# A change to a kernel

A Trainium2 kernel in raw Bass for eight cores. Each change is traced through the code before it is run; then its result is given, and at the end why.

## The inputs

From the reference program:

~~~python
kernel_name = 'mk_dlrm_tower_d1_rec_r8_9b49f5'
~~~

The reference program's inputs, by name, type and shape, before any split over the cores:

~~~text
dense_ctx: float32 [1024, 16]
ids: int32 [1024, 39]
tbl_0: float32 [1250, 16]
tbl_1: float32 [12500, 16]
tbl_2: float32 [1250, 16]
tbl_3: float32 [125000, 16]
tbl_4: float32 [12500, 16]
tbl_5: float32 [1000, 16]
tbl_6: float32 [12500, 16]
tbl_7: float32 [125000, 16]
tbl_8: float32 [1250, 16]
tbl_9: float32 [125000, 16]
tbl_10: float32 [1000, 16]
tbl_11: float32 [12500, 16]
tbl_12: float32 [1000, 16]
tbl_13: float32 [1250, 16]
tbl_14: float32 [125000, 16]
tbl_15: float32 [1250, 16]
tbl_16: float32 [12500, 16]
tbl_17: float32 [1000, 16]
tbl_18: float32 [125000, 16]
tbl_19: float32 [1250, 16]
tbl_20: float32 [1000, 16]
tbl_21: float32 [125000, 16]
tbl_22: float32 [125000, 16]
tbl_23: float32 [1000, 16]
tbl_24: float32 [125000, 16]
tbl_25: float32 [1000, 16]
tbl_26: float32 [12500, 16]
tbl_27: float32 [125000, 16]
tbl_28: float32 [125000, 16]
tbl_29: float32 [1000, 16]
tbl_30: float32 [12500, 16]
tbl_31: float32 [125000, 16]
tbl_32: float32 [1000, 16]
tbl_33: float32 [125000, 16]
tbl_34: float32 [12500, 16]
tbl_35: float32 [125000, 16]
tbl_36: float32 [12500, 16]
tbl_37: float32 [125000, 16]
tbl_38: float32 [1000, 16]
W_top1: float32 [400, 512]
b_top1: float32 [512]
W_top2: float32 [512, 256]
b_top2: float32 [256]
W_top3: float32 [256, 1]
L0_rec_f0: float32 [1521, 128]
L0_rec_f1: float32 [4992, 128]
L0_rec_f2: float32 [4992, 128]
~~~

## The kernel

This version passes the check below.

~~~python
from contextlib import ExitStack
import concourse.bass as bass
from concourse import mybir
ALU = mybir.AluOpType
ACT = mybir.ActivationFunctionType
AX = mybir.AxisListType
F32 = mybir.dt.float32
F32R = mybir.dt.float32r
I32 = mybir.dt.int32
CORES = 8
BATCH = 1024
ROWS = BATCH // CORES
P = 128
F = 39
D = 16
M = 128
CR = P // D
CHUNKS = ROWS // CR
BLOCKS = [[0], [1]] + [[c, c + 1] for c in range(2, CHUNKS - 2, 2)] + [[CHUNKS - 2], [CHUNKS - 1]]
NB = len(BLOCKS)
WIDEST = 2 * P
HID1, HID2 = 512, 256
H1T, H2T = HID1 // P, HID2 // P
SH = 3
L0 = 7
XP = F + 1
KR = SH * XP
COPIES = -(-(KR + SH * (L0 - 1)) // F)
PARTS = ((0, 3), (3, 6), (6, 7))
NP = len(PARTS)
FIELDS_AT_ONCE = {1: 13, 2: 8}
GATHERS = [-(-F // FIELDS_AT_ONCE[len(b)]) for b in BLOCKS]
GATHERS_BEFORE = 15
GATHERS_IN = [4, 3, 5, 5, 5, 5, 0, 0, 0, 0]
assert GATHERS_BEFORE + sum(GATHERS_IN) == sum(GATHERS) and len(GATHERS_IN) == NB
GATHER0 = [sum(GATHERS[:b]) for b in range(NB)]
FU = 4
GROUPS = -(-F // FU)
UNITS = [(b, c, g) for b in range(NB) for g in range(GROUPS) for c in BLOCKS[b]]
UNIT0 = [sum(GROUPS * len(x) for x in BLOCKS[:b]) for b in range(NB)]
UR = 5
PR = 8
AR = 2
W1_PIECES = [(0, 8), (8, 16), (16, 24), (24, 32), (32, 36), (36, F)]
HALF = P // 2
HR = CR // 2
WARM_FIRST, WARM_SECOND, WARM_NEXT, WARM_LAST = 4, 1, 1, 2
W1_BY_POOL = {13: (3,), 14: (4, 5)}
LATE_FROM, LATE_AT_ONCE = 5, 3
def fields_of(g):
    return min(FU, F - FU * g)
ALONE = {0: (1, 3, 5, 6, 8), 1: (1, 3, 5, 7, 9), CHUNKS - 2: (3, 5, 7, 8, 9), CHUNKS - 1: (3, 5, 7, 8)}
def on_vector(c, g):
    if g == 0:
        return False
    if c in ALONE:
        return g in ALONE[c]
    return c % 2 == 0
VECTOR = [u for u in UNITS if on_vector(*u[1:])]
VECTOR_OF = {c: [u for u in VECTOR if u[1] == c] for c in range(CHUNKS)}
SUMMED = [c for c in range(CHUNKS) if VECTOR_OF[c]]
SEEDS = [u for u in UNITS if u[1] in SUMMED and u[2] == 0]
POOLED = [u for u in UNITS if u not in VECTOR and u not in SEEDS]
POOLED_OF = {c: [u for u in POOLED if u[1] == c] for c in range(CHUNKS)}
BY_POOL = [c for c in range(CHUNKS) if POOLED_OF[c]]
LAST = CHUNKS - 1
MIXED = [c for c in BY_POOL if c in SUMMED]
JOINED = [c for c in MIXED if c < 2]
FOLDED = [c for c in BY_POOL if c not in MIXED or c in JOINED]
BY_VECTOR = [c for c in SUMMED if c not in JOINED]
MERGE_GROUPS = (4,)
MERGED = {(b, c, g): (b, c, g + 1) for b in range(2, NB) for c in BLOCKS[b][1:] for g in MERGE_GROUPS}
SUMMANDS_OF = {c: [u for u in POOLED_OF[c] if u not in MERGED and u != UNITS[-1]] for c in range(CHUNKS)}
ADDED = [u for u in POOLED if u in SUMMANDS_OF[u[1]][1:]]
def weighed(u, fields=None):
    at = VECTOR.index(u)
    return sum(fields_of(v[2]) for v in VECTOR[:at]) + (fields_of(u[2]) if fields is None else fields)
def additions(u):
    mine = SUMMANDS_OF[u[1]]
    return ADDED.index(mine[1] if u == mine[0] else u) + 1
def merges(b):
    return [u for u in MERGED if u[0] == b]
def width(b):
    return P * len(BLOCKS[b])
def row0(b):
    return CR * BLOCKS[b][0]
def gather_rows(b, i):
    at = FIELDS_AT_ONCE[len(BLOCKS[b])]
    return min(at, F - at * i) * CR * len(BLOCKS[b])
PE_TURN, PE_G, PE_L0 = 1, 9.5, (5, 6, 8)
DVE_Z, DVE_M0, DVE_SUMS = (0, 0.5, 1.5), 8, 8.5
POOL_JOIN = 0
ACT_COLS, ACT_M0, ACT_G = 1, 7.5, (9.5, 9.5)
FIRST_TURN, FIRST_M0, FIRST_DIAG = 3, (7, 8), 6
FIRST_Z, FIRST_L0 = (0, 0, 1), (5, 6, 7)
ACT_DIAG, MERGE_LATER = 6.5, 3
def place(b, tenths):
    return int(tenths * len(BLOCKS[b]) * GROUPS / 10)
def parts_at(b, tenths, first):
    return [t if b == 0 else place(b, t) for t in (first if b == 0 else tenths)]
def cin_tower(nc, a, out):
    with ExitStack() as ctx:
        def sb(name, shape, dt=F32):
            return ctx.enter_context(nc.sbuf_tensor(name, shape, dt))
        def ps(name, shape):
            return ctx.enter_context(nc.psum_tensor(name, shape, F32))
        def sem(name):
            return ctx.enter_context(nc.semaphore(name))
        w0 = sb("w0", [P, L0, M])
        w1_hi = sb("w1_hi", [P, F, M], F32R)
        w1_lo = sb("w1_lo", [P, F, M], F32R)
        w2 = sb("w2", [P, F, M])
        wt1 = sb("wt1", [P, 3, HID1])
        wt1_ctx = sb("wt1_ctx", [D, HID1])
        wt2 = sb("wt2", [P, H1T, HID2])
        wt3 = sb("wt3", [P, H2T])
        bt1 = sb("bt1", [P, H1T])
        bt2 = sb("bt2", [P, H2T])
        ident = sb("ident", [P, P])
        mask = sb("mask", [P, HR])
        ids = sb("ids", [P, 2, sum(GATHERS)], I32)
        at_row = sb("at_row", [P, sum(GATHERS)], I32)
        emb = sb("emb", [P, sum(GATHERS), D])
        ctx_t = sb("ctx_t", [D, ROWS])
        x_rot = sb("x_rot", [P, 2, L0 + 1, WIDEST])
        z = sb("z", [P, L0, WIDEST])
        m0_hi = sb("m0_hi", [P, 2, WIDEST], F32R)
        m0_lo = sb("m0_lo", [P, 2, WIDEST], F32R)
        x_cols = sb("x_cols", [P, CHUNKS, F])
        prod = sb("prod", [P, PR, FU, M])
        acc_p = sb("acc_p", [P, AR, FU, M])
        half = sb("half", [P, 2, M])
        acc_v = sb("acc_v", [P, AR, FU, M])
        m1 = sb("m1", [P, CHUNKS, M])
        x_diag = sb("x_diag", [P, CHUNKS, F + 1, HR])
        g2 = sb("g2", [P, F + 1, ROWS])
        sums0 = sb("sums0", [P, ROWS])
        sums2 = sb("sums2", [P, ROWS])
        h1 = sb("h1", [P, H1T, ROWS])
        h2 = sb("h2", [P, H2T, ROWS])
        y = sb("y", [1, ROWS])
        w1_in = g2[:, 0:F]
        w0_swapped = prod[:, 0:2].rearrange("p a f m -> p (a f) m")[:, 0:L0]
        u_ps = ps("u_ps", [P, UR, FU * M])
        m0_ps = ps("m0_ps", [P, 512])
        g_ps = [ps("g_ps_low", [P, 512]), ps("g_ps_high", [P, 512])]
        x_dram = [nc.dram_tensor(f"x_block{b}", (COPIES * F, CR * len(BLOCKS[b]), D), F32, kind="Internal").ap()
                  for b in range(NB)]
        s_ids = sem("s_ids")
        s_at_row = sem("s_at_row")
        s_gather = [sem(f"s_gather{col}") for col in range(sum(GATHERS))]
        s_stored = [sem(f"s_stored{b}") for b in range(NB)]
        s_x = [sem(f"s_x{b}") for b in range(NB)]
        s_x_rest = [sem(f"s_x_rest{b}") for b in range(NB)]
        s_w0_in = sem("s_w0_in")
        s_masks = sem("s_masks")
        s_w1_in = [sem(f"s_w1_in{p}") for p in range(len(W1_PIECES))]
        s_w0 = sem("s_w0")
        s_w1_hi = sem("s_w1_hi")
        s_w1_lo = [sem(f"s_w1_lo{p}") for p in range(len(W1_PIECES))]
        s_mask_field = sem("s_mask_field")
        s_late = sem("s_late")
        s_turned = sem("s_turned")
        s_cols = sem("s_cols")
        s_z = sem("s_z")
        s_l0 = sem("s_l0")
        s_m0_hi = sem("s_m0_hi")
        s_m0_lo = sem("s_m0_lo")
        s_sums0 = sem("s_sums0")
        s_u = sem("s_u")
        s_acc = sem("s_acc")
        s_prod = sem("s_prod")
        s_add = sem("s_add")
        s_merged = sem("s_merged")
        s_half = sem("s_half")
        s_fold = sem("s_fold")
        s_seed = sem("s_seed")
        s_join = sem("s_join")
        s_last = sem("s_last")
        s_sum_half = sem("s_sum_half")
        s_sum = sem("s_sum")
        s_diag = sem("s_diag")
        s_g = sem("s_g")
        s_g2 = sem("s_g2")
        s_l2 = sem("s_l2")
        s_z2 = sem("s_z2")
        s_h1_ps = sem("s_h1_ps")
        s_h1_act = sem("s_h1_act")
        s_h2_act = sem("s_h2_act")
        s_h1 = sem("s_h1")
        s_h2_ps = sem("s_h2_ps")
        s_h2 = sem("s_h2")
        s_y_ps = sem("s_y_ps")
        s_y = sem("s_y")
        s_out = sem("s_out")
        LATE = [*((w2[:, lo:hi], a["w2"][:, lo:hi]) for lo, hi in W1_PIECES),
                (wt1[:], a["wt1"]), (wt1_ctx[:], a["wt1_ctx"]), (wt2[:], a["wt2"]),
                (wt3[:], a["wt3"]), (bt1[:], a["bt1"]), (bt2[:], a["bt2"]), (ctx_t[:], a["ctx"])]
        assert len(LATE) <= LATE_AT_ONCE * (NB - LATE_FROM)
        def load_w1(eng, p):
            lo, hi = W1_PIECES[p]
            eng.dma_start(w1_in[:, lo:hi], a["w1"][:, lo:hi]).then_inc(s_w1_in[p], 16)
        def h1_bank(m):
            return (u_ps[:, (len(UNITS) - UR + m) % UR] if m else m0_ps)[:, 0:ROWS]
        def wait_m1(eng, c):
            if c in BY_VECTOR:
                eng.wait_ge(s_sum, BY_VECTOR.index(c) + 1)
            else:
                eng.wait_ge(s_fold, FOLDED.index(c) + 1)
        def wait_bank(eng, i):
            u = UNITS[i]
            if on_vector(*u[1:]):
                eng.wait_ge(s_acc, weighed(u))
            elif u in SEEDS:
                eng.wait_ge(s_seed, SEEDS.index(u) + 1)
            else:
                eng.wait_ge(s_prod, POOLED.index(u) + 1)
        block = ctx.enter_context(nc.Block())
        @block.sync
        def _(sp):
            def store_x(b):
                rows, at = CR * len(BLOCKS[b]), FIELDS_AT_ONCE[len(BLOCKS[b])]
                for i in range(GATHERS[b]):
                    n, col = gather_rows(b, i), GATHER0[b] + i
                    sp.wait_ge(s_gather[col], 16)
                    sp.dma_start(bass.AP(x_dram[b].tensor, at * i * rows * D, [[D, n], [F * rows * D, COPIES], [1, D]]),
                                 emb[0:n, col, :].unsqueeze(1).broadcast_to([n, COPIES, D])).then_inc(s_stored[b], 16)
            def load_x(b):
                sp.wait_ge(s_stored[b], 16 * GATHERS[b])
                if b >= 2:
                    sp.wait_ge(s_z, NP * (b - 1))
                    sp.wait_ge(s_turned, b - 1)
                n, slot = width(b), b % 2
                k1 = PARTS[0][1]
                for k, done in ((range(0, k1), s_x[b]), (None, s_x[b]), (range(k1, L0), s_x_rest[b])):
                    if k is None:
                        sp.dma_start(x_rot[0:KR, slot, L0, 0:n],
                                     bass.AP(x_dram[b].tensor, 0, [[0, SH], [n, XP], [1, n]])).then_inc(done, 16)
                    else:
                        sp.dma_start(x_rot[0:KR, slot, k.start:k.stop, 0:n],
                                     bass.AP(x_dram[b].tensor, SH * n * k.start, [[n, KR], [SH * n, len(k)], [1, n]]))\
                            .then_inc(done, 16)
            sp.dma_start(ids[:], a["ids"]).then_inc(s_ids, 16)
            store_x(0)
            sp.dma_start(w0_swapped[0:KR], a["w0_swapped"]).then_inc(s_w0_in, 16)
            for b in range(NB):
                load_x(b)
                if b == 1:
                    load_w1(sp, 4)
                    load_w1(sp, 5)
                if b >= LATE_FROM:
                    for dst, src in LATE[LATE_AT_ONCE * (b - LATE_FROM):LATE_AT_ONCE * (b - LATE_FROM + 1)]:
                        sp.dma_start(dst, src).then_inc(s_late, 16)
                if b + 1 < NB:
                    store_x(b + 1)
                if b == 0:
                    load_w1(sp, 3)
            sp.wait_ge(s_y, 1)
            sp.dma_start(out, y[:]).then_inc(s_out, 16)
            sp.wait_ge(s_out, 16)
        @block.gpsimd
        def _(pool):
            def gather(b, i):
                n, col = gather_rows(b, i), GATHER0[b] + i
                nc.gpsimd.indirect_dma_start(
                    emb[0:n, col, :], None, a["tables"],
                    bass.IndirectOffsetOnAxis(ap=at_row[0:n, col:col + 1], axis=0)).then_inc(s_gather[col], 16)
            def add(u):
                b, c, g = u
                n, nth = fields_of(g), SUMMANDS_OF[c].index(u)
                place_in = BY_POOL.index(c)
                slot = place_in % AR
                pool.wait_ge(s_prod, POOLED.index(u) + 1)
                for merged in (v for v in MERGED if MERGED[v] == u):
                    pool.wait_ge(s_merged, list(MERGED).index(merged) + 1)
                if nth == 1:
                    if place_in >= AR:
                        old = BY_POOL[place_in - AR]
                        if old in FOLDED:
                            pool.wait_ge(s_half, FOLDED.index(old) + 1)
                        else:
                            pool.wait_ge(s_join, MIXED.index(old) + 1)
                    before = prod[:, POOLED.index(SUMMANDS_OF[c][0]) % PR, 0:n]
                else:
                    pool.wait_ge(s_add, additions(SUMMANDS_OF[c][nth - 1]))
                    before = acc_p[:, slot, 0:n]
                nc.gpsimd.tensor_tensor(acc_p[:, slot, 0:n], before, prod[:, POOLED.index(u) % PR, 0:n], ALU.add)\
                    .then_inc(s_add, 1)
            def fold(c):
                nth, slot = FOLDED.index(c), BY_POOL.index(c) % AR
                pool.wait_ge(s_add, additions(SUMMANDS_OF[c][-1]))
                if c in JOINED:
                    pool.wait_ge(s_acc, weighed(VECTOR_OF[c][-1]))
                    nc.gpsimd.tensor_tensor(acc_p[:, slot], acc_p[:, slot], acc_v[:, SUMMED.index(c) % AR], ALU.add)\
                        .then_inc(s_join, 1)
                    pool.wait_ge(s_join, MIXED.index(c) + 1)
                if nth > 0:
                    pool.wait_ge(s_fold, nth)
                nc.gpsimd.tensor_tensor(half[:], acc_p[:, slot, 0:2], acc_p[:, slot, 2:4], ALU.add).then_inc(s_half, 1)
                pool.wait_ge(s_half, nth + 1)
                nc.gpsimd.tensor_tensor(m1[:, c], half[:, 0], half[:, 1], ALU.add).then_inc(s_fold, 1)
            def w1_low(p):
                lo, hi = W1_PIECES[p]
                pool.wait_ge(s_w1_hi, p + 1)
                nc.gpsimd.tensor_tensor(w1_lo[:, lo:hi], w1_in[:, lo:hi], w1_hi[:, lo:hi].bitcast(F32),
                                        ALU.subtract).then_inc(s_w1_lo[p], 1)
            pool.wait_ge(s_ids, 16)
            nc.gpsimd.tensor_tensor(at_row[:], ids[:, 0], ids[:, 1], ALU.add).then_inc(s_at_row, 1)
            pool.wait_ge(s_at_row, 1)
            todo = [(b, i) for b in range(NB) for i in range(GATHERS[b])]
            for n in range(GATHERS_BEFORE):
                gather(*todo.pop(0))
                for p in W1_BY_POOL.get(n, ()):
                    w1_low(p)
            for b in range(NB):
                mine = [u for u in POOLED if u[0] == b]
                for n, u in enumerate(mine):
                    if u in ADDED:
                        add(u)
                    share = GATHERS_IN[b]
                    for _ in range(share * (n + 1) // len(mine) - share * n // len(mine)):
                        gather(*todo.pop(0))
                    if u[1] in FOLDED and u[1] not in JOINED and u == POOLED_OF[u[1]][-1]:
                        fold(u[1])
                    if b > 0 and n == POOL_JOIN:
                        for c in BLOCKS[b - 1]:
                            if c in JOINED:
                                fold(c)
            assert not todo
        @block.scalar
        def _(act):
            def copy(dst, src, **kw):
                return nc.scalar.activation(dst, src, ACT.Copy, **kw)
            def move_cols(b):
                n, c0 = len(BLOCKS[b]), BLOCKS[b][0]
                act.wait_ge(s_turned, b + 1)
                copy(x_cols[:, c0:c0 + n, :], m0_ps[:, 0:F * n].rearrange("p (c f) -> p c f", f=F)).then_inc(s_cols, 1)
            def m0_high(b):
                act.wait_ge(s_l0, b + 1)
                if b >= 2:
                    act.wait_ge(s_u, UNIT0[b - 1])
                copy(m0_hi[:, b % 2, 0:width(b)], m0_ps[:, 0:width(b)]).then_inc(s_m0_hi, 1)
            def move_g(b, j):
                n = len(BLOCKS[b])
                act.wait_ge(s_g, 2 * b + j + 1)
                to = g2[:, :, row0(b):row0(b) + CR * n].rearrange("p f (c j r) -> p c j f r", j=2, r=HR)[:, :, j]
                copy(to, g_ps[j][:, 0:n * (F + 1) * HR].rearrange("p (c f r) -> p c f r", c=n, r=HR))\
                    .then_inc(s_g2, 1)
            def diagonal(b):
                cs = slice(BLOCKS[b][0], BLOCKS[b][-1] + 1)
                act.wait_ge(s_cols, b + 1)
                for r in range(HR):
                    copy(x_diag[:, cs, 0:F, r], x_cols[:, cs, :], scale=mask[:, r:r + 1]).then_inc(s_diag, 1)
            def weigh(u):
                b, c, g = u
                i = UNITS.index(u)
                act.wait_ge(s_cols, b + 1)
                if u in SEEDS:
                    nth = SEEDS.index(u)
                    to, done = acc_v[:, nth % AR], s_seed
                    if nth >= AR:
                        old = SUMMED[nth - AR]
                        if old in JOINED:
                            act.wait_ge(s_join, MIXED.index(old) + 1)
                        else:
                            act.wait_ge(s_sum, BY_VECTOR.index(old) + 1)
                else:
                    nth = POOLED.index(u)
                    to, done = prod[:, nth % PR], s_prod
                    if nth >= PR:
                        if POOLED[nth - PR] in MERGED:
                            act.wait_ge(s_merged, list(MERGED).index(POOLED[nth - PR]) + 1)
                        else:
                            act.wait_ge(s_add, additions(POOLED[nth - PR]))
                act.wait_ge(s_u, i + 1)
                for f in range(fields_of(g)):
                    last = copy(to[:, f], u_ps[:, i % UR, M * f:M * (f + 1)],
                                scale=x_cols[:, c, FU * g + f:FU * g + f + 1])
                last.then_inc(done, 1)
            def w1_high(p):
                lo, hi = W1_PIECES[p]
                act.wait_ge(s_w1_in[p], 16)
                copy(w1_hi[:, lo:hi], w1_in[:, lo:hi]).then_inc(s_w1_hi, 1)
            act.dma_start(w0[0:KR], a["w0"]).then_inc(s_w0_in, 16)
            act.dma_start(ident[:], a["ident"]).then_inc(s_masks, 16)
            act.dma_start(mask[:], a["mask"]).then_inc(s_masks, 16)
            load_w1(act, 0)
            load_w1(act, 1)
            act.wait_ge(s_w1_in[0], 16)
            load_w1(act, 2)
            w1_high(0)
            w1_high(1)
            w1_high(2)
            move_cols(0)
            m0_high(0)
            w1_high(3)
            act.wait_ge(s_masks, 32)
            for b in range(NB):
                for n, u in enumerate(x for x in UNITS if x[0] == b):
                    if b + 1 < NB:
                        if n == place(b, ACT_COLS):
                            move_cols(b + 1)
                        if n == (place(b, ACT_M0) if b > 0 else FIRST_M0[0]):
                            m0_high(b + 1)
                    if n == (FIRST_DIAG if b == 0 else place(b, ACT_DIAG) if b + 1 < NB else 0):
                        diagonal(b)
                    for j in range(2):
                        if 0 < b < NB - 2 and n == place(b, ACT_G[j]):
                            move_g(b - 1, j)
                    if u not in VECTOR:
                        weigh(u)
                    if b == 0 and n == 1:
                        w1_high(4)
                        w1_high(5)
            for b in range(NB - 3, NB):
                for j in range(2):
                    move_g(b, j)
            act.wait_ge(s_late, 16 * len(LATE))
            for m in range(1, H1T, 2):
                act.wait_ge(s_h1_ps, m + 1)
                nc.scalar.activation(h1[:, m], h1_bank(m), ACT.Relu, bias=bt1[:, m:m + 1]).then_inc(s_h1_act, 1)
            act.wait_ge(s_h2_ps, 2)
            nc.scalar.activation(h2[:, 1], g_ps[0][:, 0:ROWS], ACT.Relu, bias=bt2[:, 1:2]).then_inc(s_h2_act, 1)
        @block.vector
        def _(dve):
            def products(b, p):
                k0, k1 = PARTS[p]
                n, w = KR, width(b)
                if p == 0:
                    dve.wait_ge(s_x[b], 32)
                if p == 1:
                    dve.wait_ge(s_x_rest[b], 16)
                if b > 0:
                    dve.wait_ge(s_l0, b)
                nc.vector.tensor_tensor(
                    z[0:n, k0:k1, 0:w], x_rot[0:n, b % 2, k0:k1, 0:w],
                    x_rot[0:n, b % 2, L0:L0 + 1, 0:w].broadcast_to([n, k1 - k0, w]), ALU.mult).then_inc(s_z, 1)
            def m0_low(b):
                w = width(b)
                dve.wait_ge(s_m0_hi, b + 1)
                nc.vector.tensor_tensor(m0_lo[:, b % 2, 0:w], m0_ps[:, 0:w], m0_hi[:, b % 2, 0:w].bitcast(F32),
                                        ALU.subtract).then_inc(s_m0_lo, 1)
            def layer0_sums(b):
                nc.vector.tensor_reduce(sums0[:, row0(b):row0(b) + CR * len(BLOCKS[b])],
                                        m0_ps[:, 0:width(b)].rearrange("p (r d) -> p r d", d=D), AX.X, ALU.add)\
                    .then_inc(s_sums0, 1)
            def weigh(u):
                b, c, g = u
                i, slot = UNITS.index(u), SUMMED.index(c) % AR
                nth = VECTOR_OF[c].index(u)
                dve.wait_ge(s_cols, b + 1)
                if nth == 0:
                    dve.wait_ge(s_seed, SUMMED.index(c) + 1)
                dve.wait_ge(s_u, i + 1)
                for f in range(fields_of(g)):
                    acc = acc_v[:, slot, f]
                    if nth > 0:
                        dve.wait_ge(s_acc, weighed(VECTOR_OF[c][nth - 1], f + 1))
                    nc.vector.scalar_tensor_tensor(acc, u_ps[:, i % UR, M * f:M * (f + 1)],
                                                   x_cols[:, c, FU * g + f:FU * g + f + 1], acc, ALU.mult, ALU.add)\
                        .then_inc(s_acc, 1)
            def merge(u):
                one, other = POOLED.index(u), POOLED.index(MERGED[u])
                dve.wait_ge(s_prod, max(one, other) + 1)
                nc.vector.tensor_tensor(prod[:, other % PR], prod[:, one % PR], prod[:, other % PR], ALU.add)\
                    .then_inc(s_merged, 1)
            def join(c, upto):
                acc = acc_v[:, SUMMED.index(c) % AR]
                dve.wait_ge(s_acc, weighed(VECTOR_OF[c][upto - 1]))
                dve.wait_ge(s_add, additions(SUMMANDS_OF[c][-1]))
                nc.vector.tensor_tensor(acc, acc, acc_p[:, BY_POOL.index(c) % AR], ALU.add).then_inc(s_join, 1)
            def add_last():
                n, acc = fields_of(UNITS[-1][2]), acc_v[:, SUMMED.index(LAST) % AR]
                dve.wait_ge(s_join, len(MIXED))
                dve.wait_ge(s_prod, len(POOLED))
                nc.vector.tensor_tensor(acc[:, 0:n], acc[:, 0:n], prod[:, (len(POOLED) - 1) % PR, 0:n], ALU.add)\
                    .then_inc(s_last, 1)
            def sum_up(c):
                nth, acc = BY_VECTOR.index(c), acc_v[:, SUMMED.index(c) % AR]
                if c == LAST:
                    dve.wait_ge(s_last, 1)
                elif c in MIXED:
                    dve.wait_ge(s_join, MIXED.index(c) + 1)
                else:
                    dve.wait_ge(s_acc, weighed(VECTOR_OF[c][-1]))
                nc.vector.tensor_tensor(acc[:, 0:2], acc[:, 0:2], acc[:, 2:4], ALU.add).then_inc(s_sum_half, 1)
                dve.wait_ge(s_sum_half, nth + 1)
                nc.vector.tensor_tensor(m1[:, c], acc[:, 0], acc[:, 1], ALU.add).then_inc(s_sum, 1)
            def w1_low(p):
                lo, hi = W1_PIECES[p]
                dve.wait_ge(s_w1_hi, p + 1)
                nc.vector.tensor_tensor(w1_lo[:, lo:hi], w1_in[:, lo:hi], w1_hi[:, lo:hi].bitcast(F32),
                                        ALU.subtract).then_inc(s_w1_lo[p], 1)
            dve.wait_ge(s_masks, 32)
            nc.vector.tensor_copy(x_diag[:, :, F, :], mask[:].unsqueeze(1).broadcast_to([P, CHUNKS, HR]))\
                .then_inc(s_mask_field, 1)
            w1_low(0)
            w1_low(1)
            w1_low(2)
            dve.wait_ge(s_w0_in, 32)
            nc.vector.tensor_tensor(w0[0:KR], w0[0:KR], w0_swapped[0:KR], ALU.add).then_inc(s_w0, 1)
            for p in range(NP):
                products(0, p)
            m0_low(0)
            layer0_sums(0)
            for b in range(NB):
                for n, u in enumerate(x for x in UNITS if x[0] == b):
                    if b + 1 < NB:
                        for p in range(NP):
                            if n == parts_at(b, DVE_Z, FIRST_Z)[p]:
                                products(b + 1, p)
                        if n == (place(b, DVE_M0) if b > 0 else FIRST_M0[1]):
                            m0_low(b + 1)
                        if n == place(b, DVE_SUMS):
                            layer0_sums(b + 1)
                    for merged in merges(b):
                        if n == UNITS.index(MERGED[merged]) - UNIT0[b] + MERGE_LATER:
                            merge(merged)
                    if b == NB - 1 and n == 0:
                        for c in BLOCKS[b - 1]:
                            join(c, len(VECTOR_OF[c]))
                            sum_up(c)
                    if u in VECTOR:
                        weigh(u)
                        if u[1] in BY_VECTOR and u[1] not in MIXED and u == VECTOR_OF[u[1]][-1]:
                            sum_up(u[1])
            join(LAST, len(VECTOR_OF[LAST]))
            add_last()
            sum_up(LAST)
            dve.wait_ge(s_l2, 1)
            nc.vector.tensor_copy(sums2[:], g_ps[0][:, 0:ROWS]).then_inc(s_z2, 1)
            dve.wait_ge(s_late, 16 * len(LATE))
            for m in range(0, H1T, 2):
                dve.wait_ge(s_h1_ps, m + 1)
                nc.vector.tensor_scalar(h1[:, m], h1_bank(m), bt1[:, m:m + 1], 0.0, ALU.add, ALU.max).then_inc(s_h1, 1)
            dve.wait_ge(s_h2_ps, 1)
            nc.vector.tensor_scalar(h2[:, 0], g_ps[1][:, 0:ROWS], bt2[:, 0:1], 0.0, ALU.add, ALU.max).then_inc(s_h2, 1)
            dve.wait_ge(s_y_ps, 1)
            nc.vector.tensor_copy(y[:], m0_ps[0:1, 0:ROWS]).then_inc(s_y, 1)
        @block.tensor
        def _(pe):
            def turn_x(b):
                pe.wait_ge(s_x[b], 32)
                if b > 0:
                    pe.wait_ge(s_sums0, b)
                for k in range(len(BLOCKS[b])):
                    last = nc.tensor.transpose(m0_ps[:, F * k:F * (k + 1)],
                                               x_rot[0:F, b % 2, L0, P * k:P * (k + 1)], ident[0:F, 0:F])
                last.then_inc(s_turned, 1)
            def layer0(b, p):
                w = width(b)
                if p == 0:
                    pe.wait_ge(s_cols, b + 1)
                    pe.wait_ge(s_w0, 1)
                pe.wait_ge(s_z, NP * b + p + 1)
                for k in range(*PARTS[p]):
                    last = nc.tensor.matmul(m0_ps[:, 0:w], w0[0:KR, k], z[0:KR, k, 0:w],
                                            start=(k == 0), stop=(k == L0 - 1))
                if p == NP - 1:
                    last.then_inc(s_l0, 1)
            def inner_products(i):
                b, c, g = UNITS[i]
                if i == UNIT0[b]:
                    pe.wait_ge(s_m0_hi, b + 1)
                lo, hi = FU * g, FU * g + fields_of(g)
                if b == 0:
                    piece = next(p for p, (f0, f1) in enumerate(W1_PIECES) if hi <= f1)
                    pe.wait_ge(s_w1_lo[piece], 1)
                if i >= UR:
                    wait_bank(pe, i - UR)
                cols = slice(P * BLOCKS[b].index(c), P * (BLOCKS[b].index(c) + 1))
                m_hi, m_lo = m0_hi[:, b % 2, cols], m0_lo[:, b % 2, cols]
                w_hi = w1_hi[:, lo:hi].rearrange("p f m -> p (f m)")
                w_lo = w1_lo[:, lo:hi].rearrange("p f m -> p (f m)")
                bank = u_ps[:, i % UR, 0:(hi - lo) * M]
                nc.tensor.matmul(bank, m_hi, w_hi, start=True, stop=False)
                nc.tensor.matmul(bank, m_hi, w_lo, start=False, stop=False)
                if i == UNIT0[b]:
                    pe.wait_ge(s_m0_lo, b + 1)
                nc.tensor.matmul(bank, m_lo, w_hi, start=False, stop=True).then_inc(s_u, 1)
            def layer2_sums(b):
                pe.wait_ge(s_diag, HR * (b + 1))
                if b == 0:
                    pe.wait_ge(s_mask_field, 1)
                else:
                    pe.wait_ge(s_g2, 2 * b)
                for c in BLOCKS[b]:
                    wait_m1(pe, c)
                n = (F + 1) * HR
                for k, c in enumerate(BLOCKS[b]):
                    for j in range(2):
                        on = slice(HALF * j, HALF * (j + 1))
                        last = nc.tensor.matmul(g_ps[j][:, n * k:n * (k + 1)], m1[on, c],
                                                x_diag[on, c].rearrange("p f r -> p (f r)"), start=True, stop=True)
                        if c == BLOCKS[b][-1]:
                            last.then_inc(s_g, 1)
            def layer2():
                pe.wait_ge(s_g2, 2 * NB)
                pe.wait_ge(s_late, 16 * len(LATE))
                for f in range(F):
                    last = nc.tensor.matmul(g_ps[0][:, 0:ROWS], w2[:, f], g2[:, f], start=(f == 0), stop=(f == F - 1))
                last.then_inc(s_l2, 1)
            def hidden1(m, k, values, w):
                last = nc.tensor.matmul(h1_bank(m), w[:, P * m:P * (m + 1)], values, start=(k == 0), stop=(k == 3))
                if k == 3:
                    last.then_inc(s_h1_ps, 1)
            def hidden2():
                for k in range(H1T):
                    if k % 2 == 0:
                        pe.wait_ge(s_h1, k // 2 + 1)
                    else:
                        pe.wait_ge(s_h1_act, k // 2 + 1)
                    for m in range(H2T):
                        last = nc.tensor.matmul(g_ps[1 - m][:, 0:ROWS], wt2[:, k, P * m:P * (m + 1)], h1[:, k],
                                                start=(k == 0), stop=(k == H1T - 1))
                        if k == H1T - 1:
                            last.then_inc(s_h2_ps, 1)
            def output():
                for k, half_done in enumerate((s_h2, s_h2_act)):
                    pe.wait_ge(half_done, 1)
                    last = nc.tensor.matmul(m0_ps[0:1, 0:ROWS], wt3[:, k:k + 1], h2[:, k],
                                            start=(k == 0), stop=(k == H2T - 1))
                last.then_inc(s_y_ps, 1)
            def keep_warm(n, bank, numbers):
                for _ in range(n):
                    nc.tensor.matmul(bank, ident[:], numbers, start=True, stop=True)
            pe.wait_ge(s_masks, 32)
            pe.wait_ge(s_w1_in[0], 16)
            keep_warm(WARM_FIRST, u_ps[:, UR - 1], w1_in[:, 0:FU].rearrange("p f m -> p (f m)"))
            turn_x(0)
            for p in range(NP):
                layer0(0, p)
            keep_warm(WARM_SECOND, u_ps[:, UR - 1, 0:P], w1_in[:, 0])
            for b in range(NB):
                for n in range(GROUPS * len(BLOCKS[b])):
                    if b + 1 < NB:
                        if n == (place(b, PE_TURN) if b > 0 else FIRST_TURN):
                            turn_x(b + 1)
                        for p in range(NP):
                            if n == parts_at(b, PE_L0, FIRST_L0)[p]:
                                layer0(b + 1, p)
                    if 0 < b < NB - 2 and n == place(b, PE_G):
                        layer2_sums(b - 1)
                    inner_products(UNIT0[b] + n)
            def known(m):
                hidden1(m, 0, sums0[:], wt1[:, 0])
                hidden1(m, 1, ctx_t[:], wt1_ctx)
            layer2_sums(NB - 3)
            pe.wait_ge(s_late, 16 * len(LATE))
            pe.wait_ge(s_sums0, NB)
            known(0)
            layer2_sums(NB - 2)
            for m in range(1, H1T):
                wait_bank(pe, len(UNITS) - UR + m)
                known(m)
            spare = u_ps[:, len(UNITS) % UR, 0:P]
            wait_bank(pe, len(UNITS) - UR)
            wait_bank(pe, len(UNITS) - 1)
            keep_warm(WARM_NEXT, spare, w2[:, 0])
            layer2_sums(NB - 1)
            keep_warm(WARM_LAST, spare, w2[:, 0])
            layer2()
            for m in range(H1T):
                hidden1(m, 2, g2[:, F], wt1[:, 1])
            pe.wait_ge(s_z2, 1)
            for m in range(H1T):
                hidden1(m, 3, sums2[:], wt1[:, 2])
            hidden2()
            output()
def kernel(**inputs):
    import numpy as np
    import concourse.bacc as bacc
    from concourse.bass_utils import run_bass_kernel_spmd
    x = {k: np.asarray(v) for k, v in inputs.items()}
    tables = [x[f"tbl_{f}"] for f in range(F)]
    first_row = np.cumsum([0] + [len(t) for t in tables[:-1]]).astype(np.int32)
    fields = np.zeros((P, sum(GATHERS)), np.int64)
    rows = np.zeros((P, sum(GATHERS)), np.int64)
    for b in range(NB):
        n, at = CR * len(BLOCKS[b]), FIELDS_AT_ONCE[len(BLOCKS[b])]
        for i in range(GATHERS[b]):
            p = np.arange(gather_rows(b, i))
            fields[p, GATHER0[b] + i] = at * i + p // n
            rows[p, GATHER0[b] + i] = row0(b) + p % n
    f0 = x["L0_rec_f0"].reshape(F, F, M)
    field = np.arange(F)
    w0 = np.zeros((KR, L0, M), f0.dtype)
    w0_swapped = np.zeros((KR, L0, M), f0.dtype)
    for k in range(L0):
        for s in range(SH):
            other, on = (field + s + SH * k) % F, XP * s + field
            if s + SH * k <= F // 2:
                w0[on, k] = f0[field, other]
            if 0 < s + SH * k <= F // 2:
                w0_swapped[on, k] = f0[other, field]
    p = np.arange(P)
    shared = {
        "tables": np.concatenate(tables, axis=0),
        "w0": w0, "w0_swapped": w0_swapped,
        "w1": x["L0_rec_f1"].reshape(F, M, M).transpose(1, 0, 2),
        "w2": x["L0_rec_f2"].reshape(F, M, M).transpose(1, 0, 2),
        "wt1": x["W_top1"][:3 * M].reshape(3, M, HID1).transpose(1, 0, 2),
        "wt1_ctx": x["W_top1"][3 * M:],
        "wt2": x["W_top2"].reshape(H1T, P, HID2).transpose(1, 0, 2),
        "wt3": x["W_top3"].reshape(H2T, P).T,
        "bt1": x["b_top1"].reshape(H1T, P).T,
        "bt2": x["b_top2"].reshape(H2T, P).T,
        "ident": np.eye(P, dtype=np.float32),
        "mask": (p[:, None] // D % HR == np.arange(HR)[None, :]).astype(np.float32),
    }
    shared = {k: np.ascontiguousarray(v) for k, v in shared.items()}
    per_core = []
    for core in range(CORES):
        mine = slice(ROWS * core, ROWS * (core + 1))
        own = {"ids": np.stack([x["ids"][mine][rows, fields], first_row[fields]], axis=1),
               "ctx": np.ascontiguousarray(x["dense_ctx"][mine].T)}
        per_core.append({f"in_{k}": v for k, v in {**shared, **own}.items()})
    nc = bacc.Bacc("TRN2", target_bir_lowering=False, num_devices=CORES)
    args = {k[3:]: nc.dram_tensor(k, v.shape, mybir.dt.from_np(v.dtype), kind="ExternalInput").ap()
            for k, v in per_core[0].items()}
    out = nc.dram_tensor("out", (ROWS, 1), F32, kind="ExternalOutput").ap()
    cin_tower(nc, args, out.rearrange("r o -> o r"))
    r = run_bass_kernel_spmd(nc, per_core, core_ids=list(range(CORES)))
    return np.concatenate([r.results[core]["out"] for core in range(CORES)], axis=0)
~~~

## The check

Each version is built for the chip and then run in the instruction-level simulator with its race detector on. The run must end, and the outputs must be finite and agree with the reference within bounds. A version can fail by a data race, a semaphore race, a deadlock, NaN or inf, wrong values, a read of memory that it has not written, or a refusal by the build. The simulator fills memory that was never written with NaN and refuses most reads of bytes that still belong to an earlier tile. The race detector takes semaphore waits and drains, with what follows from them, as order. Queue order serves between TensorE's matmuls and transposes, except in the row-tile case below; on another engine it does not order a compute instruction's write after an earlier compute instruction's read, whatever the distance. It also counts as data races, when nothing orders them, two engines on one PSUM bank and 32-partition quadrant, reads included; two matmuls from different row tiles of one tiling mode into one bank and quadrant; and two Pool instructions in which different Q7 cores both read or both write the same 16 partitions, the cores being counted from each operand's start partition. A wait on an engine's compute instruction covers its earlier compute instructions. Most reads of SBUF or PSUM bytes last written under another tensor's name are refused, padding included.

## Change 1, to the kernel above

~~~diff
--- before.py
+++ after.py
@@ -34,6 +34,9 @@
 GATHERS_IN = [4, 3, 5, 5, 5, 5, 0, 0, 0, 0]
 assert GATHERS_BEFORE + sum(GATHERS_IN) == sum(GATHERS) and len(GATHERS_IN) == NB
 GATHER0 = [sum(GATHERS[:b]) for b in range(NB)]
+ONCHIP = 2
+IDS_FIRST = GATHER0[ONCHIP]
+FG = FIELDS_AT_ONCE[1]
 FU = 4
 GROUPS = -(-F // FU)
 UNITS = [(b, c, g) for b in range(NB) for g in range(GROUPS) for c in BLOCKS[b]]
@@ -44,8 +47,8 @@
 W1_PIECES = [(0, 8), (8, 16), (16, 24), (24, 32), (32, 36), (36, F)]
 HALF = P // 2
 HR = CR // 2
-WARM_FIRST, WARM_SECOND, WARM_NEXT, WARM_LAST = 4, 1, 1, 2
-W1_BY_POOL = {13: (3,), 14: (4, 5)}
+WARM_FIRST, WARM_BETWEEN, WARM_SECOND, WARM_NEXT, WARM_LAST = 10, 3, 1, 1, 2
+W1_BY_POOL = {10: (3,), 11: (4, 5)}
 LATE_FROM, LATE_AT_ONCE = 5, 3
 def fields_of(g):
     return min(FU, F - FU * g)
@@ -91,8 +94,9 @@
 DVE_Z, DVE_M0, DVE_SUMS = (0, 0.5, 1.5), 8, 8.5
 POOL_JOIN = 0
 ACT_COLS, ACT_M0, ACT_G = 1, 7.5, (9.5, 9.5)
-FIRST_TURN, FIRST_M0, FIRST_DIAG = 3, (7, 8), 6
-FIRST_Z, FIRST_L0 = (0, 0, 1), (5, 6, 7)
+FIRST_TURN, FIRST_ROT, FIRST_M0, FIRST_DIAG = 2, 4, (8, 8), 6
+FIRST_SPREAD, FIRST_COLS = 0, 1
+FIRST_Z, FIRST_L0 = (3, 3, 4), (6, 7, 8)
 ACT_DIAG, MERGE_LATER = 6.5, 3
 def place(b, tenths):
     return int(tenths * len(BLOCKS[b]) * GROUPS / 10)
@@ -122,6 +126,12 @@
         at_row = sb("at_row", [P, sum(GATHERS)], I32)
         emb = sb("emb", [P, sum(GATHERS), D])
         ctx_t = sb("ctx_t", [D, ROWS])
+        row_sel = sb("row_sel", [P, CR])
+        field_sel = sb("field_sel", [P, P // CR])
+        e_x = sb("e_x", [P, F // FG, P])
+        x_wrap = sb("x_wrap", [P, 4 * F])
+        x_base = sb("x_base", [P, KR])
+        base_sb = sb("base_sb", [P, P])
         x_rot = sb("x_rot", [P, 2, L0 + 1, WIDEST])
         z = sb("z", [P, L0, WIDEST])
         m0_hi = sb("m0_hi", [P, 2, WIDEST], F32R)
@@ -144,14 +154,21 @@
         u_ps = ps("u_ps", [P, UR, FU * M])
         m0_ps = ps("m0_ps", [P, 512])
         g_ps = [ps("g_ps_low", [P, 512]), ps("g_ps_high", [P, 512])]
-        x_dram = [nc.dram_tensor(f"x_block{b}", (COPIES * F, CR * len(BLOCKS[b]), D), F32, kind="Internal").ap()
-                  for b in range(NB)]
+        x_dram = {b: nc.dram_tensor(f"x_block{b}", (COPIES * F, CR * len(BLOCKS[b]), D), F32, kind="Internal").ap()
+                  for b in range(ONCHIP, NB)}
+        s_ids_first = sem("s_ids_first")
         s_ids = sem("s_ids")
         s_at_row = sem("s_at_row")
+        s_ident = sem("s_ident")
+        s_sel = sem("s_sel")
+        s_e_x = sem("s_e_x")
+        s_wrap = sem("s_wrap")
+        s_rot = sem("s_rot")
+        s_base_sb = sem("s_base_sb")
         s_gather = [sem(f"s_gather{col}") for col in range(sum(GATHERS))]
-        s_stored = [sem(f"s_stored{b}") for b in range(NB)]
-        s_x = [sem(f"s_x{b}") for b in range(NB)]
-        s_x_rest = [sem(f"s_x_rest{b}") for b in range(NB)]
+        s_stored = {b: sem(f"s_stored{b}") for b in range(ONCHIP, NB)}
+        s_x = {b: sem(f"s_x{b}") for b in range(ONCHIP, NB)}
+        s_x_rest = {b: sem(f"s_x_rest{b}") for b in range(ONCHIP, NB)}
         s_w0_in = sem("s_w0_in")
         s_masks = sem("s_masks")
         s_w1_in = [sem(f"s_w1_in{p}") for p in range(len(W1_PIECES))]
@@ -202,6 +219,10 @@
             eng.dma_start(w1_in[:, lo:hi], a["w1"][:, lo:hi]).then_inc(s_w1_in[p], 16)
         def h1_bank(m):
             return (u_ps[:, (len(UNITS) - UR + m) % UR] if m else m0_ps)[:, 0:ROWS]
+        base_ps = m0_ps[:, 2 * P:3 * P]
+        def rotated(k0, k1):
+            j, at = (0, k0) if k1 <= 3 else (1, k0 - 3)
+            return g_ps[j][:, P * at:P * (at + k1 - k0)].rearrange("p (k n) -> p k n", n=P)
         def wait_m1(eng, c):
             if c in BY_VECTOR:
                 eng.wait_ge(s_sum, BY_VECTOR.index(c) + 1)
@@ -227,7 +248,7 @@
                                  emb[0:n, col, :].unsqueeze(1).broadcast_to([n, COPIES, D])).then_inc(s_stored[b], 16)
             def load_x(b):
                 sp.wait_ge(s_stored[b], 16 * GATHERS[b])
-                if b >= 2:
+                if b >= ONCHIP + 2:
                     sp.wait_ge(s_z, NP * (b - 1))
                     sp.wait_ge(s_turned, b - 1)
                 n, slot = width(b), b % 2
@@ -240,21 +261,21 @@
                         sp.dma_start(x_rot[0:KR, slot, k.start:k.stop, 0:n],
                                      bass.AP(x_dram[b].tensor, SH * n * k.start, [[n, KR], [SH * n, len(k)], [1, n]]))\
                             .then_inc(done, 16)
-            sp.dma_start(ids[:], a["ids"]).then_inc(s_ids, 16)
-            store_x(0)
+            sp.dma_start(ids[:, :, 0:IDS_FIRST], a["ids"][:, :, 0:IDS_FIRST]).then_inc(s_ids_first, 16)
+            sp.dma_start(ident[:], a["ident"]).then_inc(s_ident, 16)
+            sp.dma_start(ids[:, :, IDS_FIRST:], a["ids"][:, :, IDS_FIRST:]).then_inc(s_ids, 16)
             sp.dma_start(w0_swapped[0:KR], a["w0_swapped"]).then_inc(s_w0_in, 16)
-            for b in range(NB):
+            sp.dma_start(mask[:], a["mask"]).then_inc(s_masks, 16)
+            for p in (3, 4, 5):
+                load_w1(sp, p)
+            store_x(ONCHIP)
+            for b in range(ONCHIP, NB):
                 load_x(b)
-                if b == 1:
-                    load_w1(sp, 4)
-                    load_w1(sp, 5)
                 if b >= LATE_FROM:
                     for dst, src in LATE[LATE_AT_ONCE * (b - LATE_FROM):LATE_AT_ONCE * (b - LATE_FROM + 1)]:
                         sp.dma_start(dst, src).then_inc(s_late, 16)
                 if b + 1 < NB:
                     store_x(b + 1)
-                if b == 0:
-                    load_w1(sp, 3)
             sp.wait_ge(s_y, 1)
             sp.dma_start(out, y[:]).then_inc(s_out, 16)
             sp.wait_ge(s_out, 16)
@@ -304,11 +325,17 @@
                 pool.wait_ge(s_w1_hi, p + 1)
                 nc.gpsimd.tensor_tensor(w1_lo[:, lo:hi], w1_in[:, lo:hi], w1_hi[:, lo:hi].bitcast(F32),
                                         ALU.subtract).then_inc(s_w1_lo[p], 1)
-            pool.wait_ge(s_ids, 16)
-            nc.gpsimd.tensor_tensor(at_row[:], ids[:, 0], ids[:, 1], ALU.add).then_inc(s_at_row, 1)
+            pool.wait_ge(s_ids_first, 16)
+            nc.gpsimd.tensor_tensor(at_row[:, 0:IDS_FIRST], ids[:, 0, 0:IDS_FIRST], ids[:, 1, 0:IDS_FIRST], ALU.add)\
+                .then_inc(s_at_row, 1)
             pool.wait_ge(s_at_row, 1)
             todo = [(b, i) for b in range(NB) for i in range(GATHERS[b])]
             for n in range(GATHERS_BEFORE):
+                if n == IDS_FIRST:
+                    pool.wait_ge(s_ids, 16)
+                    nc.gpsimd.tensor_tensor(at_row[:, IDS_FIRST:], ids[:, 0, IDS_FIRST:], ids[:, 1, IDS_FIRST:], ALU.add)\
+                        .then_inc(s_at_row, 1)
+                    pool.wait_ge(s_at_row, 2)
                 gather(*todo.pop(0))
                 for p in W1_BY_POOL.get(n, ()):
                     w1_low(p)
@@ -334,7 +361,14 @@
             def move_cols(b):
                 n, c0 = len(BLOCKS[b]), BLOCKS[b][0]
                 act.wait_ge(s_turned, b + 1)
+                if b < ONCHIP:
+                    act.wait_ge(s_wrap, 2 * b + 1)
                 copy(x_cols[:, c0:c0 + n, :], m0_ps[:, 0:F * n].rearrange("p (c f) -> p c f", f=F)).then_inc(s_cols, 1)
+            def copy_base(b):
+                act.wait_ge(s_rot, 3 * b + 1)
+                if b > 0:
+                    act.wait_ge(s_z, NP * b)
+                copy(base_sb[0:KR], base_ps[0:KR]).then_inc(s_base_sb, 1)
             def m0_high(b):
                 act.wait_ge(s_l0, b + 1)
                 if b >= 2:
@@ -382,24 +416,25 @@
                 act.wait_ge(s_w1_in[p], 16)
                 copy(w1_hi[:, lo:hi], w1_in[:, lo:hi]).then_inc(s_w1_hi, 1)
             act.dma_start(w0[0:KR], a["w0"]).then_inc(s_w0_in, 16)
-            act.dma_start(ident[:], a["ident"]).then_inc(s_masks, 16)
-            act.dma_start(mask[:], a["mask"]).then_inc(s_masks, 16)
             load_w1(act, 0)
             load_w1(act, 1)
             act.wait_ge(s_w1_in[0], 16)
             load_w1(act, 2)
             w1_high(0)
+            move_cols(0)
+            copy_base(0)
             w1_high(1)
+            m0_high(0)
             w1_high(2)
-            move_cols(0)
-            m0_high(0)
             w1_high(3)
-            act.wait_ge(s_masks, 32)
+            act.wait_ge(s_masks, 16)
             for b in range(NB):
                 for n, u in enumerate(x for x in UNITS if x[0] == b):
                     if b + 1 < NB:
                         if n == place(b, ACT_COLS):
                             move_cols(b + 1)
+                        if b == 0 and n == FIRST_ROT - 1:
+                            copy_base(1)
                         if n == (place(b, ACT_M0) if b > 0 else FIRST_M0[0]):
                             m0_high(b + 1)
                     if n == (FIRST_DIAG if b == 0 else place(b, ACT_DIAG) if b + 1 < NB else 0):
@@ -426,15 +461,46 @@
             def products(b, p):
                 k0, k1 = PARTS[p]
                 n, w = KR, width(b)
-                if p == 0:
-                    dve.wait_ge(s_x[b], 32)
-                if p == 1:
-                    dve.wait_ge(s_x_rest[b], 16)
+                if b < ONCHIP:
+                    if p < 2:
+                        dve.wait_ge(s_rot, 3 * b + p + 2)
+                    if p == 0:
+                        dve.wait_ge(s_base_sb, b + 1)
+                    shifted, base = rotated(k0, k1)[0:n], base_sb[0:n].unsqueeze(1)
+                else:
+                    if p == 0:
+                        dve.wait_ge(s_x[b], 32)
+                    if p == 1:
+                        dve.wait_ge(s_x_rest[b], 16)
+                    shifted, base = x_rot[0:n, b % 2, k0:k1, 0:w], x_rot[0:n, b % 2, L0:L0 + 1, 0:w]
                 if b > 0:
                     dve.wait_ge(s_l0, b)
-                nc.vector.tensor_tensor(
-                    z[0:n, k0:k1, 0:w], x_rot[0:n, b % 2, k0:k1, 0:w],
-                    x_rot[0:n, b % 2, L0:L0 + 1, 0:w].broadcast_to([n, k1 - k0, w]), ALU.mult).then_inc(s_z, 1)
+                nc.vector.tensor_tensor(z[0:n, k0:k1, 0:w], shifted, base.broadcast_to([n, k1 - k0, w]), ALU.mult)\
+                    .then_inc(s_z, 1)
+            def selectors():
+                dve.wait_ge(s_ident, 16)
+                nc.vector.tensor_reduce(row_sel[:], ident[:].rearrange("p (f r) -> p r f", r=CR), AX.X, ALU.add)\
+                    .then_inc(s_sel, 1)
+                nc.vector.tensor_reduce(field_sel[:], ident[:].rearrange("p (f r) -> p f r", r=CR), AX.X, ALU.add)\
+                    .then_inc(s_sel, 1)
+            def spread_rows(b, i):
+                n, col = gather_rows(b, i), GATHER0[b] + i
+                dve.wait_ge(s_gather[col], 16)
+                dve.wait_ge(s_sel, 2)
+                if b > 0:
+                    dve.wait_ge(s_turned, b)
+                nc.vector.tensor_tensor(e_x[0:n, i].rearrange("p (r d) -> p r d", d=D),
+                                        emb[0:n, col].unsqueeze(1).broadcast_to([n, CR, D]),
+                                        row_sel[0:n].unsqueeze(2).broadcast_to([n, CR, D]), ALU.mult).then_inc(s_e_x, 1)
+            def wrap_cols(b):
+                dve.wait_ge(s_turned, b + 1)
+                if b > 0:
+                    dve.wait_ge(s_rot, 3 * b)
+                nc.vector.tensor_copy(x_wrap[:].rearrange("p (w f) -> p w f", f=F),
+                                      m0_ps[:, 0:F].unsqueeze(1).broadcast_to([P, 4, F])).then_inc(s_wrap, 1)
+                dve.wait_ge(s_wrap, 2 * b + 1)
+                nc.vector.tensor_copy(x_base[:].rearrange("p (s f) -> p s f", f=XP),
+                                      x_wrap[:, 0:XP].unsqueeze(1).broadcast_to([P, SH, XP])).then_inc(s_wrap, 1)
             def m0_low(b):
                 w = width(b)
                 dve.wait_ge(s_m0_hi, b + 1)
@@ -491,20 +557,30 @@
                 dve.wait_ge(s_w1_hi, p + 1)
                 nc.vector.tensor_tensor(w1_lo[:, lo:hi], w1_in[:, lo:hi], w1_hi[:, lo:hi].bitcast(F32),
                                         ALU.subtract).then_inc(s_w1_lo[p], 1)
-            dve.wait_ge(s_masks, 32)
+            selectors()
+            spread_rows(0, 0)
+            spread_rows(0, 1)
+            dve.wait_ge(s_w0_in, 32)
+            nc.vector.tensor_tensor(w0[0:KR], w0[0:KR], w0_swapped[0:KR], ALU.add).then_inc(s_w0, 1)
+            spread_rows(0, 2)
+            wrap_cols(0)
+            w1_low(0)
+            for p in range(NP):
+                products(0, p)
+            w1_low(1)
+            m0_low(0)
+            layer0_sums(0)
+            w1_low(2)
+            dve.wait_ge(s_masks, 16)
             nc.vector.tensor_copy(x_diag[:, :, F, :], mask[:].unsqueeze(1).broadcast_to([P, CHUNKS, HR]))\
                 .then_inc(s_mask_field, 1)
-            w1_low(0)
-            w1_low(1)
-            w1_low(2)
-            dve.wait_ge(s_w0_in, 32)
-            nc.vector.tensor_tensor(w0[0:KR], w0[0:KR], w0_swapped[0:KR], ALU.add).then_inc(s_w0, 1)
-            for p in range(NP):
-                products(0, p)
-            m0_low(0)
-            layer0_sums(0)
             for b in range(NB):
                 for n, u in enumerate(x for x in UNITS if x[0] == b):
+                    if b == 0 and n == FIRST_SPREAD:
+                        for i in range(GATHERS[1]):
+                            spread_rows(1, i)
+                    if b == 0 and n == FIRST_COLS:
+                        wrap_cols(1)
                     if b + 1 < NB:
                         for p in range(NP):
                             if n == parts_at(b, DVE_Z, FIRST_Z)[p]:
@@ -539,6 +615,25 @@
             nc.vector.tensor_copy(y[:], m0_ps[0:1, 0:ROWS]).then_inc(s_y, 1)
         @block.tensor
         def _(pe):
+            def place_cols(b, i):
+                n = gather_rows(b, i)
+                pe.wait_ge(s_e_x, GATHER0[b] + i + 1)
+                if b > 0 and i == 0:
+                    pe.wait_ge(s_sums0, b)
+                last = nc.tensor.matmul(m0_ps[:, FG * i:FG * (i + 1)], e_x[0:n, i], field_sel[0:n, 0:FG],
+                                        start=True, stop=True)
+                if i == GATHERS[b] - 1:
+                    last.then_inc(s_turned, 1)
+            def rotate_x(b):
+                pe.wait_ge(s_wrap, 2 * b + 2)
+                pe.wait_ge(s_cols, b + 1)
+                if b > 0:
+                    pe.wait_ge(s_z, NP * b)
+                nc.tensor.transpose(base_ps[0:KR], x_base[:], ident[:]).then_inc(s_rot, 1)
+                for k in range(L0):
+                    last = nc.tensor.transpose(rotated(k, k + 1)[0:KR, 0], x_wrap[:, SH * k:SH * k + KR], ident[:])
+                    if k in (2, L0 - 1):
+                        last.then_inc(s_rot, 1)
             def turn_x(b):
                 pe.wait_ge(s_x[b], 32)
                 if b > 0:
@@ -624,18 +719,25 @@
             def keep_warm(n, bank, numbers):
                 for _ in range(n):
                     nc.tensor.matmul(bank, ident[:], numbers, start=True, stop=True)
-            pe.wait_ge(s_masks, 32)
-            pe.wait_ge(s_w1_in[0], 16)
-            keep_warm(WARM_FIRST, u_ps[:, UR - 1], w1_in[:, 0:FU].rearrange("p f m -> p (f m)"))
-            turn_x(0)
+            pe.wait_ge(s_ident, 16)
+            keep_warm(WARM_FIRST, u_ps[:, UR - 1, 0:P], ident[:])
+            for i in range(GATHERS[0]):
+                place_cols(0, i)
+                keep_warm(WARM_BETWEEN if i + 1 < GATHERS[0] else 0, u_ps[:, UR - 1, 0:P], ident[:])
+            rotate_x(0)
             for p in range(NP):
                 layer0(0, p)
-            keep_warm(WARM_SECOND, u_ps[:, UR - 1, 0:P], w1_in[:, 0])
+            keep_warm(WARM_SECOND, u_ps[:, UR - 1, 0:P], ident[:])
             for b in range(NB):
                 for n in range(GROUPS * len(BLOCKS[b])):
                     if b + 1 < NB:
-                        if n == (place(b, PE_TURN) if b > 0 else FIRST_TURN):
+                        if b > 0 and n == place(b, PE_TURN):
                             turn_x(b + 1)
+                        if b == 0 and n == FIRST_TURN:
+                            for i in range(GATHERS[1]):
+                                place_cols(1, i)
+                        if b == 0 and n == FIRST_ROT:
+                            rotate_x(1)
                         for p in range(NP):
                             if n == parts_at(b, PE_L0, FIRST_L0)[p]:
                                 layer0(b + 1, p)
~~~

### Trace

1. The hunks in diff order.
 - Constants: `ONCHIP = 2`, `IDS_FIRST = GATHER0[2]`, `FG = 13`, warm counts, `W1_BY_POOL` at 10 and 11, and the `FIRST_*` places.
 - New SBUF: `row_sel [P, CR]`, `field_sel [P, P // CR]`, `e_x`, `x_wrap`, `x_base`, `base_sb`.
 - `x_dram`, `s_stored`, `s_x` and `s_x_rest` become dicts from block 2. New semaphores: `s_ids_first`, `s_ident`, `s_sel`, `s_e_x`, `s_wrap`, `s_rot`, `s_base_sb`.
 - `base_ps` is `m0_ps` columns 256:384; `rotated` is in the two `g_ps` banks.
 - SP: ids in two DMAs, ident, mask and w1 pieces 3 to 5 here; stores and loads from block 2.
 - Pool: `at_row` in two adds.
 - ACT: `move_cols` waits on `s_wrap`; new `copy_base`; the mask wait falls to 16.
 - DVE: `selectors`, `spread_rows`, `wrap_cols`, and `products` in two forms.
 - PE: `place_cols`, `rotate_x`, new prologue.

2. Constants. `CR` = 128 / 16 = 8 and `CHUNKS` = 16. `BLOCKS` is two singles, six pairs and two singles, so `NB` = 10. `GATHERS` = 3, 3, six times 5, 3, 3 = 42, and 15 + 27 = 42. `IDS_FIRST` = 6. `gather_rows(0, i)` = 13 * 8 = 104 for i = 0, 1, 2. `F // FG` = 3 matches the three gathers. New SBUF is 32 + 64 + 1536 + 624 + 480 + 512 = 3248 bytes a partition over a total of about 179 KB, far below the roughly 208 KiB usable.

3. Ids. Does any gather read `at_row` before it is written? Gathers 0 to 5 follow `s_at_row` >= 1, which covers columns 0:6. At n = 6 Pool waits `s_ids` 16, adds columns 6:42 and waits `s_at_row` 2 before gather 6. Pieces 3 to 5 of `w1_low` wait `s_w1_hi` 4, 5 and 6, which ACT increments; ACT calls `w1_high(4)` after unit 1 of block 0, and its waits up to there must be fed. That is taken up in step 7.

4. `selectors`, first call. `ident[:].rearrange("p (f r) -> p r f", r=CR)` has r = 8 and f = 128 / 8 = 16, so the view is [128, 8, 16]. Reducing over `AX.X`, the innermost dim f, gives [128, 8]. `row_sel` is [P, CR] = [128, 8]. They agree, and row_sel[p, r] is 1 where p % 8 = r, as `spread_rows` needs for emb rows laid out as field * 8 + row.

5. `selectors`, second call. The output is `field_sel[:]`, declared `[P, P // CR]` = [128, 16]. Its input is once more `ident[:].rearrange("p (f r) -> p r f", r=CR)`, that is [128, 8, 16], with `AX.X`. Reduced over f this leaves [128, 8]: 8 results a partition for an output of 16 elements. Can the two be reconciled? The free input size is 128 and the output is 16 wide; 128 / 16 = 8 would be a reduction over r, but the innermost dim of this view is f, of 16. A [128, 16] result needs the view with r innermost, p // 8 selecting the field. The printed line does not have that order, so output and reduced input disagree in shape, 16 against 8.

6. What does the mismatch lead to? The Trainium skill page on DVE scalar operands and write accounting says that the elements written must equal what the destination pattern promises, and that fewer hang the kernel. So the operand pair is illegal as an instruction; a builder that compares the shapes refuses it when the line is traced. If it were let through, 8 columns of `field_sel` would hold the r selector and the others nothing, while `place_cols` reads `field_sel[0:n, 0:FG]`, 13 columns, of which 8 to 12 would be unwritten. Even fully written, the content p % 8 would place rows, not fields, in the columns. No schedule gives a correct result.

7. Remaining places: `m0_ps` bank. PE writes columns 0:13, 13:26, 26:39 and increments `s_turned` on the last. DVE reads in `wrap_cols` after `s_turned`; ACT reads in `move_cols` only after `s_wrap` 2b + 1, so the two readers do not share the bank at once. `rotate_x` waits `s_wrap` 2b + 2 and `s_cols` b + 1 before writing `base_ps`. `copy_base` waits `s_rot` 3b + 1; meanwhile PE does not write `m0_ps`, until `layer0` waits `s_z`, whose first product waits `s_base_sb`. That closes. ACT order is `w1_high(0)`, `move_cols(0)`, `copy_base(0)`, `w1_high(1)`, `m0_high(0)`, and so on. DVE's `w1_low(0)` needs only the first, so there is no cycle there. Block 0's units then need `s_l0`, fed by three products, and the order holds.

8. `g_ps` banks. Transposes k = 0 to 2 fill bank low, 3 * 128 = 384 columns, and the second `s_rot` increment comes at k = 2; k = 3 to 6 fill bank high, 512 columns, with the third at k = 6. `products(b, 0)` waits 3b + 2, and part 1 waits 3b + 3. DVE reads low while PE writes high, different banks. `rotate_x(1)` waits `s_z` 3, after all block 0 reads. Each product takes one PSUM tensor and one SBUF tensor, `base_sb`, which the PSUM rule allows.

9. Wrap arithmetic. `x_wrap` has 156 columns; the last slice starts at 18 and ends at 138. Position 40s + f plus 3k, modulo 39, is f + s + 3k, agreeing with the host's `other`. `x_base` repeats columns 0:40, giving f, and the padding position is written with field 0. So this part is sound.

10. Loads. `load_x(2)` and `load_x(3)` skip the slot wait, since blocks 0 and 1 no longer use `x_rot`; from block 4 it waits `s_z` 3(b - 1) and `s_turned` b - 1, covering block b - 2. The removed `s_masks` 32 waits become 16, with one DMA now raising it, while ident has its own semaphore on DVE and PE. ACT reads mask after `s_masks` 16.

11. Weighing. The synchronisation around the new path closes. The fault met first and certain on every schedule is the second `tensor_reduce` in `selectors`, whose [128, 8] reduction is directed to a [128, 16] output. The forecast is a refusal when the kernel is built; if no shape check applied there, unwritten columns or wrong selectors would follow instead.

Verdict before the run: the build refuses it (chance of passing: 3 in 100).

### Result

The version passed the check.

## Why change 1 passed

A near version failed with a data race:

~~~text
PsumBankConflict: PSUM bank conflict (core 0): DVE READ(m0_ps) and the earlier PE WRITE(m0_ps) both use PSUM bank 5, partitions 0-31, and nothing orders them: the earlier instruction is PE instruction #77 and engine DVE is only synchronized with PE instructions through #70.
Prior Instruction I-2340 :  PE Matmult wait:S[s_z]>=6 out=[dt.float32@m0_ps_set:[[512, 128], [1, 128]]] in=[dt.float32@z_set+1536:[[1792, 120], [1, 128]], dt.float32@w0_set+768:[[896, 120], [1, 128]]] start_tensor_calc=False stop_tensor_calc=True tile_size=(128, 128) tile_position=(0, 0)  update:S[s_l0]++1
[cut]
~~~

From that version to this one:

~~~diff
--- before.py
+++ after.py
@@ -95,5 +95,5 @@
 POOL_JOIN = 0
 ACT_COLS, ACT_M0, ACT_G = 1, 7.5, (9.5, 9.5)
-FIRST_TURN, FIRST_ROT, FIRST_M0, FIRST_DIAG = 2, 4, (8, 9), 6
+FIRST_TURN, FIRST_ROT, FIRST_M0, FIRST_DIAG = 2, 4, (8, 8), 6
 FIRST_SPREAD, FIRST_COLS = 0, 1
 FIRST_Z, FIRST_L0 = (3, 3, 4), (6, 7, 8)
~~~

The weakest place is the DVE read of `m0_ps` for block 1. `layer0_sums` contains no wait. It is safe only because `m0_low` stands before it on the same queue with `dve.wait_ge(s_m0_hi, b + 1)`, and ACT's `m0_high` increments that semaphore after `act.wait_ge(s_l0, b + 1)`.

`place(0, 8.5)` is 8, since a block of one chunk has 10 groups, so `layer0_sums(1)` is issued at n = 8. With `FIRST_M0` at `(8, 8)`, `m0_low(1)` is also issued at n = 8, and its `if` comes before that of the sums in the loop body. The chain runs `s_l0` 2, `s_m0_hi` 2, then both DVE reads, so PE's writes and ACT's read are over.

The near version had `(8, 9)`: the sums at n = 8 came before the wait at n = 9. Its message names a DVE read of `m0_ps` against the PE matmul that waits `S[s_z]>=6` and increments `s_l0`, the last matmul of `layer0(1, 2)`. The DVE instruction is not named in the part shown, but the code leaves only `layer0_sums(1)`: `wrap_cols(1)` is issued before the products that raise `s_z` to 6, and `m0_low(1)` waits for `s_m0_hi` 2.

The rule is in the check's text and the PSUM skill page: two engines on one bank and quadrant need an order. The wait at n = 8 closes no cycle: PE's `layer0(1, 2)` at n = 8 needs `s_z` 6, which DVE supplies at n = 4.

On a chip. No chip run of this version is shown, and a pass in the simulator leaves that open.

The trace in hindsight. Step 5 is the false step. It quotes `field_sel`'s input as `"p (f r) -> p r f"`, the view that belongs to `row_sel`. The pass rules that reading out: `field_sel` must be reduced over r, view `"p (f r) -> p f r"`, which is [128, 16, 8] and gives [128, 16], 1 where p // 8 is the field. Step 5 assumed that the second line repeated the first without comparing the two strings; step 6 and the verdict in step 11 fall with it. `place_cols` reading 13 columns of the 16 would itself have shown which view was meant.

No step visited `FIRST_M0`, changed from `(7, 8)` to `(8, 8)`, against `DVE_SUMS` of 8.5. Computing `place(0, 8.5)` = 8 and reading the order of the two `if` lines would have shown how little room there is: the wait precedes the sums only by line order at one n. Steps 7 to 10 hold as far as they go.

To carry over. When placement constants of a hand-scheduled queue move, recompute every place and check that an operation with no wait of its own, such as `layer0_sums`, still comes after the one whose wait it relies on. Compare near-identical view strings character by character before calling a shape mismatch.
